# Pacing the GpSimd queue's row scatters against TensorE progress, in the attention blocks and in the expert pairs

A Trainium2 kernel in raw Bass, reviewed for correctness before it was run.

## The reference

~~~python
import numpy as np
import jax
import jax.numpy as jnp
def _softmax(x, axis=-1):
    return jax.nn.softmax(x, axis=axis)
def _gelu(x):
    return jax.nn.gelu(x, approximate=True)
def _silu(x):
    return jax.nn.silu(x)
def _sigmoid(x):
    return jax.nn.sigmoid(x)
def _layernorm(x, axis=-1, eps=1e-05):
    m = jnp.mean(x, axis=axis, keepdims=True)
    v = jnp.var(x, axis=axis, keepdims=True)
    return (x - m) / jnp.sqrt(v + eps)
def _scatter_add(tgt, idx, src, axis=0):
    return tgt.at[idx].add(src)
def _segment_sum(src, seg, n):
    return jax.ops.segment_sum(src, seg, n)
kernel_name = 'mk_xattn_ffn_d1_seqx_r8_1b0d84'
def setup_inputs(seed: int=0):
    np.random.seed(seed)
    _w = jnp.asarray
    def _rec_inputs():
        import jax
        import jax.numpy as jnp
        _rk = jax.random.key(seed)
        x = -0.0005207 + 1.001 * jax.random.normal(jax.random.fold_in(_rk, 1), (64, 64, 256), jnp.float32)
        _lenS = 64 - jax.random.randint(jax.random.fold_in(_rk, 7), (64,), 0, max(1, 64 // 4) + 1, jnp.int32)
        _lenS2 = 64 - jax.random.randint(jax.random.fold_in(_rk, 8), (64,), 0, max(1, 64 // 4) + 1, jnp.int32)
        _ctx_2048P = jax.random.normal(jax.random.fold_in(_rk, 12), (64, 16, 256), jnp.float32)
        _ctx_2048c = jax.random.dirichlet(jax.random.fold_in(_rk, 512), 0.3 * jnp.ones((16,), jnp.float32), (64, 64))
        _ctx_2048t = jnp.einsum('bsk,bkd->bsd', _ctx_2048c, _ctx_2048P)
        _ctx_2048t = _ctx_2048t * jax.lax.rsqrt(jnp.mean(jnp.square(_ctx_2048t)) + 1e-12) * 0.953939
        ctx_2048 = -5.72187e-05 + 0.999849 * (_ctx_2048t + 0.3 * jax.random.normal(jax.random.fold_in(_rk, 612), (64, 64, 256), jnp.float32))
        _validS = jnp.arange(64)[None, :] < _lenS[:, None]
        _validS2 = jnp.arange(64)[None, :] < _lenS2[:, None]
        _causal = jnp.tril(jnp.ones((64, 64), dtype=bool))
        mask_BxSx4224_bf0 = jnp.logical_not(jnp.ones((64, 64, 528), dtype=bool))
        return (x, ctx_2048, mask_BxSx4224_bf0)
    x, ctx_2048, mask_BxSx4224_bf0 = _rec_inputs()
    def _L0_xattn_setup():
        import jax, jax.numpy as jnp
        import numpy as np
        import math
        DIM = 256
        B, Q_LEN, KV_LEN = (8, 128, 512)
        key = jax.random.key(seed)
        ks = jax.random.split(key, 8)
        x = jax.random.normal(ks[0], (B, Q_LEN, DIM), dtype=jnp.float32)
        mask = jnp.zeros((B, Q_LEN, KV_LEN + Q_LEN), dtype=bool)
        k_cache = jax.random.normal(ks[1], (B, KV_LEN, DIM), dtype=jnp.float32)
        v_cache = jax.random.normal(ks[2], (B, KV_LEN, DIM), dtype=jnp.float32)
        scale = 1.0 / math.sqrt(DIM)
        wq = jax.random.normal(ks[3], (DIM, DIM), dtype=jnp.float32) * scale
        wk = jax.random.normal(ks[4], (DIM, DIM), dtype=jnp.float32) * scale
        wv = jax.random.normal(ks[5], (DIM, DIM), dtype=jnp.float32) * scale
        wo = jax.random.normal(ks[6], (DIM, DIM), dtype=jnp.float32) * scale
        return {'x': x, 'mask': mask, 'k_cache': k_cache, 'v_cache': v_cache, 'wq': wq, 'wk': wk, 'wv': wv, 'wo': wo}
    _L0_xattn_all = _L0_xattn_setup()
    _L0_xattn_in = {k: v for k, v in _L0_xattn_all.items() if k in ('wq', 'wk', 'wv', 'wo')}
    del _L0_xattn_all
    def _L0_ffn_setup():
        import jax, jax.numpy as jnp
        import numpy as np
        B, S, H = (1, 128, 256)
        E, F, FS = (32, 96, 512)
        TOP_K = 4
        SCALE = 0.02
        key = jax.random.key(seed)
        ks = jax.random.split(key, 9)
        return {'hidden_states': jax.random.normal(ks[0], (B, S, H), jnp.float32), 'router_weight': jax.random.normal(ks[1], (E, H), jnp.float32) * SCALE, 'w_gate': jax.random.normal(ks[2], (E, H, F), jnp.float32) * SCALE, 'w_up': jax.random.normal(ks[3], (E, H, F), jnp.float32) * SCALE, 'w_down': jax.random.normal(ks[4], (E, F, H), jnp.float32) * SCALE, 'sw_gate': jax.random.normal(ks[5], (H, FS), jnp.float32) * SCALE, 'sw_up': jax.random.normal(ks[6], (H, FS), jnp.float32) * SCALE, 'sw_down': jax.random.normal(ks[7], (FS, H), jnp.float32) * SCALE, 'sgate_w': jax.random.normal(ks[8], (H, 1), jnp.float32) * SCALE}
    _L0_ffn_all = _L0_ffn_setup()
    _L0_ffn_in = {k: v for k, v in _L0_ffn_all.items() if k in ('router_weight', 'w_gate', 'w_up', 'w_down', 'sw_gate', 'sw_up', 'sw_down', 'sgate_w')}
    del _L0_ffn_all
    return {'x': x, 'ctx_2048': ctx_2048, 'mask_BxSx4224_bf0': mask_BxSx4224_bf0, 'L0_xattn_wq': _L0_xattn_in['wq'], 'L0_xattn_wk': _L0_xattn_in['wk'], 'L0_xattn_wv': _L0_xattn_in['wv'], 'L0_xattn_wo': _L0_xattn_in['wo'], 'L0_ffn_router_weight': _L0_ffn_in['router_weight'], 'L0_ffn_w_gate': _L0_ffn_in['w_gate'], 'L0_ffn_w_up': _L0_ffn_in['w_up'], 'L0_ffn_w_down': _L0_ffn_in['w_down'], 'L0_ffn_sw_gate': _L0_ffn_in['sw_gate'], 'L0_ffn_sw_up': _L0_ffn_in['sw_up'], 'L0_ffn_sw_down': _L0_ffn_in['sw_down'], 'L0_ffn_sgate_w': _L0_ffn_in['sgate_w']}
def reference(x, ctx_2048, mask_BxSx4224_bf0, L0_xattn_wq, L0_xattn_wk, L0_xattn_wv, L0_xattn_wo, L0_ffn_router_weight, L0_ffn_w_gate, L0_ffn_w_up, L0_ffn_w_down, L0_ffn_sw_gate, L0_ffn_sw_up, L0_ffn_sw_down, L0_ffn_sgate_w):
    import jax
    import jax.numpy as jnp
    def _L0_xattn_ref(x, mask, k_cache, v_cache, wq, wk, wv, wo):
        import jax, jax.numpy as jnp
        import numpy as np
        import math
        DIM = 256
        B, Q_LEN, KV_LEN = (8, 128, 512)
        q = jnp.einsum('bsd,ed->bse', x, wq)
        k_new = jnp.einsum('bsd,ed->bse', x, wk)
        v_new = jnp.einsum('bsd,ed->bse', x, wv)
        k = jnp.concatenate([k_cache, k_new], axis=1)
        v = jnp.concatenate([v_cache, v_new], axis=1)
        scale = 1.0 / math.sqrt(q.shape[-1])
        scores = jnp.einsum('bqd,bkd->bqk', q, k) * scale
        attn = jax.nn.softmax(scores, axis=-1)
        out = jnp.einsum('bqk,bkd->bqd', attn, v)
        return jnp.einsum('bqd,ed->bqe', out, wo)
    def _L0_ffn_ref(hidden_states, router_weight, w_gate, w_up, w_down, sw_gate, sw_up, sw_down, sgate_w):
        import jax, jax.numpy as jnp
        import numpy as np
        B, S, H = (1, 128, 256)
        E, F, FS = (32, 96, 512)
        TOP_K = 4
        SCALE = 0.02
        b, s, h = hidden_states.shape
        x = hidden_states.reshape(-1, h)
        T = x.shape[0]
        logits = x @ router_weight.T
        probs = jax.nn.softmax(logits.astype(jnp.float32), axis=-1)
        topv, topi = jax.lax.top_k(probs, TOP_K)
        topv = topv / jnp.sum(topv, axis=-1, keepdims=True)
        topv = topv.astype(probs.dtype)
        combine = jnp.zeros((T, E), probs.dtype).at[jnp.arange(T)[:, None], topi].add(topv)
        g = jnp.einsum('th,ehf->etf', x, w_gate)
        u = jnp.einsum('th,ehf->etf', x, w_up)
        act = jax.nn.silu(g) * u
        out = jnp.einsum('te,etf,efh->th', combine, act, w_down)
        shared = jax.nn.silu(x @ sw_gate) * (x @ sw_up) @ sw_down
        out = out + jax.nn.sigmoid(x @ sgate_w) * shared
        return out.reshape(b, s, h)
    x = x + _L0_xattn_ref(_layernorm(x, axis=-1), mask_BxSx4224_bf0, ctx_2048, ctx_2048, L0_xattn_wq, L0_xattn_wk, L0_xattn_wv, L0_xattn_wo)
    x = x + _L0_ffn_ref(_layernorm(x, axis=-1), L0_ffn_router_weight, L0_ffn_w_gate, L0_ffn_w_up, L0_ffn_w_down, L0_ffn_sw_gate, L0_ffn_sw_up, L0_ffn_sw_down, L0_ffn_sgate_w)
    return x
_drawn_inputs = setup_inputs
def setup_inputs(seed=0):
    import zlib
    import numpy as np
    out = dict(_drawn_inputs(seed))
    spreads = {}
    factors = {'L0_ffn_router_weight': 8.0,
     'L0_ffn_w_gate': 8.0,
     'L0_ffn_w_up': 8.0,
     'L0_ffn_w_down': 8.0,
     'L0_ffn_sw_gate': 4.911,
     'L0_ffn_sw_up': 4.829,
     'L0_ffn_sw_down': 4.861,
     'L0_ffn_sgate_w': 8.0}
    for name, (base, spread) in spreads.items():
        noise = np.random.default_rng([zlib.crc32(name.encode()), seed]).standard_normal(out[name].shape)
        drawn = base * np.exp(spread * noise) if base else spread * noise
        out[name] = jnp.asarray(drawn.astype(out[name].dtype))
    for name, factor in factors.items():
        out[name] = (out[name] * factor).astype(out[name].dtype)
    return out
~~~

## The kernel before

This version passed the check below.

Parts that the change does not touch are left out, as marked.

~~~python
from contextlib import ExitStack
import numpy as np
import concourse.bass as bass
from concourse import mybir
ALU = mybir.AluOpType
ACT = mybir.ActivationFunctionType
AXIS = mybir.AxisListType
F32 = mybir.dt.float32
F32R = mybir.dt.float32r
BF16 = mybir.dt.bfloat16
F16 = mybir.dt.float16
I32 = mybir.dt.int32
U32 = mybir.dt.uint32
P = 128
D = 256
DC = D // P
SEQ = 64
EXPERTS = 32
TOP = 4
F = 96
FS = 512
QUARTER = 32
EPS = 1e-5
SCALE = 1.0 / 16.0
ROW = D + 3 * TOP
RING = 6
BLOCK_SCATTERS = 2 * TOP
def build_xattn_moe(nc, x, ctx_t, wq_t, wk_t, wv, wo_t, router_t, w_gate_up, w_down,
# ... lines 29 to 35 left out
    columns = whole_tiles + 4 * mixed_tiles
    pairs = slot_tiles // 2
    groups = tokens // 512
    GT = 4
    FB = FS // P
    EARLY = 4
    SENT_A_STEP = 8
    SPLIT_FROM = 8
    HEADS = 4
    DOWNS = 4
    YR = 4
    FIRST_MIXED = 3
    LEAD = 2 * FIRST_MIXED
    assert blocks >= RING and pairs % 4 == 0 and tokens * TOP == tiles * P * TOP
    assert whole_tiles == LEAD + 3 * mixed_tiles + 2 and EARLY * 512 >= 4 * 2 * DC * F
    x_v = x.rearrange("(t p) d -> p t d", p=P)
    ctx_t_v = ctx_t.rearrange("(c p) t -> p c t", p=P)
# ... lines 53 to 55 left out
    with ExitStack() as stack:
        def sb(name, shape, dt=F32):
            return stack.enter_context(nc.sbuf_tensor(name, shape, dt))
        def sem(name):
            return stack.enter_context(nc.semaphore(name))
        def under(*parts):
            with ExitStack() as passing:
                return [passing.enter_context(nc.sbuf_tensor(name, [P, words], dt))
# ... lines 64 to 178 left out
        psum = [stack.enter_context(nc.psum_tensor(f"bank{i}", [P, 512], F32)) for i in range(8)]
# ... lines 180 to 194 left out
        LAST_ORDER = ((0, 0), (0, 2), (1, 0), (1, 2), (0, 1), (0, 3), (1, 1), (1, 3),
                      *((f, t) for t in range(GT) for f in range(2, FB)))
        drain_gates, drain_ups, drain_sums = (b_k, b_t), (b_v, b_s), (b_o, b_q)
        S = {n: sem(n) for n in (
            "consts", "dve_consts", "no_rows", "shared_w", "expert_w", "down_w",
            "x_stats", "x_moments", "log_ready", "rstd_ready", "xn_ready", "xnt_psum", "xnt_ready", "xnt_lo_ready",
            "w_hi_ready", "w_lo_ready", "wvo_psum", "ctxt_hi_ready", "ctxt_lo_ready", "c_psum", "c_ready",
            "q_psum", "qt_ready", "k_psum", "kt_ready", "v_psum", "v_ready",
            "scores_psum", "negmax_ready", "probs_ready", "probst_psum", "probst_ready",
            "o_psum", "rinv_ready", "attended",
            "h_stats_s", "h_moments_s", "hn_ready", "hnt_psum", "hnt_ready",
            "logits_psum", "logits_ready", "numbered", "named_ready", "breath", "top_val_ready", "top_idx_ready",
            "top_diff_ready", "top_exp_ready", "top_sum_ready", "top_inv_ready", "weights_ready",
            "onehot_ready", "chosen_ready", "taken_ready", "pos_psum", "pos_read", "slot_ready",
            "count_psum", "ends_psum", "table_psum", "route_dve", "route_act", "tables_ready",
            "turned_psum", "gt_ready", "worked_psum", "gate_e_ready", "act_e_ready",
            "act_et_ready", "down_ready",
            "gu_copied", "rounded", "ws_hi_ready", "ws_lo_ready", "hn_hi_ready", "hn_lo_ready", "dn_copied_act", "dn_copied_dve",
# ... lines 213 to 222 left out
        AMID, BEHIND = groups, EARLY
        POOL_CONSTS = 16
        IDENT_MADE = 5
        WARMING = 16
        GATED = 2 * GT
        DVE_CONSTS = 2
        MARK = {"padded": 7, "ends": 11, "from": 30, "gate_den": 32}
# ... lines 230 to 252 left out
        def mixed(pair):
            return (pair - FIRST_MIXED) % 2 == 0 and 0 <= (pair - FIRST_MIXED) // 2 < mixed_tiles
        def mixed_until(pair):
            return min(max((pair - FIRST_MIXED) // 2 + 1, 0), mixed_tiles)
        def column_of(pair):
            return 2 * pair + 3 * mixed_until(pair - 1)
        def turned(pair):
            return pair + 4
        def worked(pair):
            return pair + 5 if pair >= 0 else 0
        def tile_loads(pair):
# ... lines 264 to 268 left out
        TURNS = ((0, 0, 0, 2), (1, 1, 1, 2), (1, 1, 1, 2), (1, 1, 1, 1))
        assert len(TURNS) == groups - BEHIND and sum(map(sum, TURNS)) == tiles // 2
        def weighed_by(g, f):
            done = sum(map(sum, TURNS[:max(g - BEHIND, 0)]))
# ... lines 273 to 278 left out
        def _(sp):
# ... lines 280 to 296 left out
            for n in range(-2, blocks):
# ... lines 298 to 314 left out
                if n >= 0:
                    for part, made in enumerate(("q_psum", "k_psum", "v_psum")):
                        wait(sp, made, min(n + 2, blocks))
                        e = 3 * (n - HEADS - 1) + part
                        if 0 <= e < EXPERTS:
                            load_expert(e)
                    if there(n + 4):
                        wait(sp, "scores_psum", n + 2)
                        load_x(n + 4)
            for e in range(3 * (blocks - HEADS - 1), EXPERTS):
                load_expert(e)
            sp.wait_ge(S["o_psum"], blocks)
            sp.wait_ge(S["su_psum"], 2 * FB)
            sp.dma_start(w_dn, w_down).then_inc(S["down_w"], 16)
            sp.wait_ge(S["tables_ready"], 5)
            for u in range(RING):
                sp.wait_ge(rows_sent[u], 16 * BLOCK_SCATTERS * len(range(u, blocks, RING)))
            for pair in range(pairs):
                u = pair % RING
                first, size = column_of(pair), QUARTER if mixed(pair) else P
                _, at = nc.values_load_multi_w_load_instructions(
                    tile_row[0:1, first:first + (5 if mixed(pair) else 2)], engines=[mybir.EngineType.SP],
                    min_val=0, max_val=EXPERTS * tokens - size,
                    skip_runtime_bounds_check_because="a tile's first row is a row of an expert's "
                                                      "region, at most its count less a tile on")
                wait(sp, "turned_psum", pair - RING + 1)
                wait(sp, "back_ready", (pair - RING) // 2 + 1)
                for q in range(P // size):
                    sp.dma_start(loaded[size * q:size * q + size, u, 0, :].bitcast(F32), sent[bass.ds(at[q], size), :]) \
                        .then_inc(tile_in[u], 16)
                sp.dma_start(loaded[:, u, 1, :].bitcast(F32), sent[bass.ds(at[P // size], P), :]).then_inc(tile_in[u], 16)
            sp.wait_ge(S["worked_psum"], worked(pairs - 1))
            for u in range(DOWNS):
                sp.wait_ge(down_sent[u], 32 * (pairs // DOWNS))
            for i in range(tiles // 2):
                wait(sp, "pick_step", i - YR + 1)
                sp.dma_start(picked[i % YR], returned_v[:, 2 * i:2 * i + 2, :, :]) \
                    .then_inc(picked_in[i % YR], 16)
            sp.wait_ge(S["pick_step"], tiles // 2)
            for t in range(tiles - GT, tiles):
                sp.wait_ge(S["shared_added"], t + 1)
                sp.dma_start(out_v[:, t, :], tile_of(t)).then_inc(S["out_done"], 16)
            sp.wait_ge(S["out_done"], 16 * (groups - 1 + GT))
        @block.gpsimd
        def _(pool):
            c = S["consts"]
            pool.memset(ident[:, :], 0.0).then_inc(c, 1)
            pool.memset(before[:, :], 1.0).then_inc(c, 1)
            pool.memset(upto[:, :], 1.0).then_inc(c, 1)
            pool.memset(no_row, 0.0).then_inc(c, 1)
            pool.wait_ge(c, 4)
            pool.affine_select(out=ident[:, :], in_=ident[:, :], compare_op=ALU.not_equal, fill=1.0,
                               base=0, pattern=[[-1, P]], channel_multiplier=1).then_inc(c, 1)
            pool.affine_select(out=before[:, :], in_=before[:, :], compare_op=ALU.is_ge, fill=0.0,
                               base=-1, pattern=[[1, P]], channel_multiplier=-1).then_inc(c, 1)
            pool.affine_select(out=upto[:, :], in_=upto[:, :], compare_op=ALU.is_ge, fill=0.0,
                               base=0, pattern=[[1, EXPERTS]], channel_multiplier=-1).then_inc(c, 1)
            pool.iota(iota_e[:, :], [[1, EXPERTS]], base=0, channel_multiplier=0,
                      allow_small_or_imprecise_dtypes=True).then_inc(c, 1)
            pool.iota(place_no[:, :, :], [[P * TOP, tiles], [1, TOP]], base=P * slot_tiles, channel_multiplier=TOP,
                      allow_small_or_imprecise_dtypes=True).then_inc(c, 1)
            pool.iota(taken[0][:, 0, :], [[tokens // P, EXPERTS]], base=0, channel_multiplier=0,
                      allow_small_or_imprecise_dtypes=True).then_inc(c, 1)
            pool.memset(ones_h[:, :], 1.0).then_inc(c, 1)
            pool.iota(slot_no[:, :], [[P, slot_tiles]], base=0, channel_multiplier=1,
                      allow_small_or_imprecise_dtypes=True).then_inc(c, 1)
            pool.iota(region[:, :], [[0, 1]], base=0, channel_multiplier=tokens,
                      allow_small_or_imprecise_dtypes=True).then_inc(c, 1)
            pool.iota(lane[:, :], [[0, 1]], base=0, channel_multiplier=1,
                      allow_small_or_imprecise_dtypes=True).then_inc(c, 1)
            pool.iota(lanes_after[:, :], [[0, 1]], base=P - 1, channel_multiplier=-1,
                      allow_small_or_imprecise_dtypes=True).then_inc(c, 1)
            pool.memset(ones_e[:, :], 1.0).then_inc(c, 1)
            pool.wait_ge(c, POOL_CONSTS)
            sends = [(b, j, k) for b in range(blocks) for j in range(2) for k in range(TOP)]
            sent_now = [0]
            breaths = [0]
            def send():
                b, j, k = sends[sent_now[0]]
                sent_now[0] += 1
                u = b % RING
                if b == 0:
                    pool.wait_ge(S["no_rows"], 16 * HEADS)
                wait(pool, "numbered", b + 1)
                wait(pool, "named_ready", b + 1)
                wait(pool, "weights_ready", b + 1)
                wait(pool, "slot_ready", b + 1)
                pool.indirect_dma_start(
                    out=sent,
                    out_offset=bass.IndirectOffsetOnAxis(ap=slot[:, 2 * b + j, k:k + 1], axis=0),
                    in_=rows[:, u, j, :], in_offset=None).then_inc(rows_sent[u], 16)
            def breathe(times):
                for _ in range(times):
                    wait(pool, "breath", breaths[0] - len(pause) + 1)
                    pool.memset(pause[breaths[0] % len(pause)][:, :], 0.0).then_inc(S["breath"], 1)
                    breaths[0] += 1
            def may_send(n):
                return sent_now[0] < len(sends) and sends[sent_now[0]][0] <= n
            for n in range(-2, blocks + 4):
                for turn in range(SENT_A_STEP):
                    if may_send(n - 6 if turn < 4 else n - 5):
                        send()
                        if n > blocks:
                            breathe(1)
            while sent_now[0] < len(sends):
                send()
                breathe(3)
            for pair in range(pairs):
                u = pair % DOWNS
                wait(pool, "back_ready", pair // 2 + 1)
                wait(pool, "down_ready", pair + 1)
                for s in range(2):
                    t = 2 * pair + s
                    pool.indirect_dma_start(
                        out=returned,
                        out_offset=bass.IndirectOffsetOnAxis(ap=back[:, t:t + 1], axis=0),
                        in_=down_e[u][:, s, :], in_offset=None).then_inc(down_sent[u], 16)
        @block.scalar
        def _(act):
            load_weight(act, 3)
            load_weight(act, 0)
            act.preload_act_table_set("natural_log_exp_and_others")
            act.wait_ge(S["consts"], IDENT_MADE)
            act.copy(ident_r[:, :], ident[:, :]).then_inc(S["rounded"], 1)
            act.copy(xn_r.rearrange("p j (c q) -> p (j c) q", c=DC),
                     ident[:, :].unsqueeze(1).broadcast_to([P, 2 * DC, P])).then_inc(S["rounded"], 1)
            act.copy(probs_r, ident[:, :].unsqueeze(1).broadcast_to([P, 2, P])).then_inc(S["rounded"], 1)
            def weight_hi(n):
                act.wait_ge(w_in[n], 16)
                act.copy(w_hi[n], w_att[n]).then_inc(S["w_hi_ready"], 1)
            def product_hi():
                act.wait_ge(S["wvo_psum"], 1)
                act.copy(w_hi[2].rearrange("p c e -> p (c e)"), b_o[:, :]).then_inc(S["w_hi_ready"], 1)
            def shared_silu(g, f):
                wait(act, "shared_psum", sums_until(g))
                wait(act, "sg_psum", FB * g + f + 1)
                act.activation(act_t[:, f, :], gate_banks[f % 2][:, :], ACT.Silu) \
                    .then_inc(S["silu_ready"], 1)
            def drain_silu(part):
                wait(act, "sg_psum", part + 1)
                act.activation(act_t[:, part % FB, :], drain_gates[part % 2][:, :], ACT.Silu) \
                    .then_inc(S["silu_ready"], 1)
            def split_ws_hi(n):
                if n == 0:
                    act.wait_ge(S["shared_w"], 16 * (DC + 1))
                piece = slice(FS * (n % 2), FS * (n % 2) + FS)
                act.copy(ws_hi[:, n // 2, piece], ws_gu[:, n // 2, piece]).then_inc(S["ws_hi_ready"], 1)
            def split_hn_hi(g):
                wait(act, "hnt_ready", 2 * g + 2)
                wait(act, "su_psum", hi_free(g))
                if g == EARLY + 2:
                    wait(act, "top_idx_ready", blocks)
                if g == 1:
                    wait(act, "scores_psum", blocks)
                    wait(act, "ctxt_lo_ready", blocks)
                act.copy(hi_of(g), group_of(hnt, g)).then_inc(S["hn_hi_ready"], 1)
            def inverse_roots(n):
                first, last = (0 if there(n + 2) else 1), (2 if there(n - 2) else 1)
                if first < last:
                    wait(act, "x_moments", min(n + 3, blocks))
                    wait(act, "h_moments_s", n - 1)
                    act.activation(log_var[:, 2 * first:2 * last].rearrange("p (w j) -> p w j", j=2),
                                   both_moments[:, first:last, :, 1], ACT.Ln, bias=eps[:, :]) \
                        .then_inc(S["log_ready"], 1)
                    wait(act, "log_ready", n + 3)
                    wait(act, "xn_ready", min(n + 2, blocks))
                    wait(act, "hn_ready", n - 2)
                    act.activation(rstd[:, 2 * first:2 * last], log_var[:, 2 * first:2 * last], ACT.Exp,
                                   scale=-0.5).then_inc(S["rstd_ready"], 1)
            load_weight(act, 4)
            act.wait_ge(S["dve_consts"], DVE_CONSTS)
            inverse_roots(-2)
            weight_hi(0)
            def number(b):
                wait(act, "hn_ready", b + 1)
                act.copy(rows[:, b % RING, :, D + 2 * TOP:ROW], place_no[:, 2 * b:2 * b + 2, :]) \
                    .then_inc(S["numbered"], 1)
            def name(b):
                wait(act, "top_idx_ready", b + 1)
                act.activation(rows[:, b % RING, :, D:D + TOP], top_idx[b % 2][:, :, 0:TOP].bitcast(I32),
                               ACT.Identity, bias=one[:, :]).then_inc(S["named_ready"], 1)
            def top_exps(b):
                wait(act, "top_diff_ready", b + 1)
                act.activation(top_exp[:, b % 2, :, :], top_exp[:, b % 2, :, :], ACT.Exp) \
                    .then_inc(S["top_exp_ready"], 1)
            for n in range(-1, blocks + 4):
                if there(n - 1):
                    b = n - 1
                    wait(act, "v_psum", b + 1)
                    for h in range(2):
                        last = act.copy(values[b % 2][SEQ:P, h::2, :],
                                        b_v[SEQ * h:SEQ * h + SEQ, :].rearrange("p (j d) -> p j d", j=2))
                    last.then_inc(S["v_ready"], 1)
                if there(n - 4):
                    b = n - 4
                    wait(act, "logits_psum", b + 1)
                    wait(act, "pos_psum", b)
                    act.copy(logits[:, 2 * b:2 * b + 2, :], logit_view).then_inc(S["logits_ready"], 1)
                if there(n - 1):
                    b = n - 1
                    wait(act, "rinv_ready", b - 1)
                    wait(act, "negmax_ready", b + 1)
                    for j in range(2):
                        last = act.activation(probs[:, j, :, :], scores[:, j, :, :], ACT.Exp,
                                              bias=negmax[:, j:j + 1], accum_out=rowsum[b % 2][:, j:j + 1])
                    last.then_inc(S["probs_ready"], 1)
                if there(n - 4):
                    number(n - 4)
                    name(n - 4)
                if there(n - 1):
                    b = n - 1
                    wait(act, "c_psum", b + 1)
                    for h in range(2):
                        last = act.copy(values[b % 2][0:SEQ, h::2, :],
# ... lines 529 to 534 left out
                if there(n):
                    wait(act, "k_psum", n + 1)
                    act.copy(kt.rearrange("p c t -> p (c t)"), b_k[:, :]).then_inc(S["kt_ready"], 1)
                if there(n - 1):
# ... lines 539 to 541 left out
                if there(n):
                    act.wait_ge(ctxt_in[n % 2], 16 * (n // 2 + 1))
                    wait(act, "c_psum", n)
                    act.copy(ctxt_hi, ctxt_sb[n % 2]).then_inc(S["ctxt_hi_ready"], 1)
                if there(n - 3):
# ... lines 547 to 564 left out
                if there(n + 1):
                    wait(act, "v_psum", n + 1)
                    wait(act, "xnt_psum", n + 2)
                    act.copy(xnt_hi.rearrange("p c t -> p (c t)"), b_t[:, :]).then_inc(S["xnt_ready"], 1)
                    if n == -1:
# ... lines 570 to 594 left out
            def copy_gate_up(pair, first=0, end=4):
                if pair == FIRST_MIXED:
                    act.wait_ge(S["su_psum"], FB * (EARLY - 1))
                    act.wait_ge(S["expert_w"], 16 * EXPERTS)
                wait(act, "worked_psum", pair - 1 if pair > FIRST_MIXED else 0)
                for q in range(first, end):
                    last = act.copy(gu_copy[:, q, :, :],
# ... lines 602 to 605 left out
            for g in range(2, EARLY):
                for f in range(FB):
                    shared_silu(g, f)
                    if g == EARLY - 1 and f == 0:
                        act.wait_ge(S["tables_ready"], 9)
                        experts_to_copy(FIRST_MIXED)
                    if g == EARLY - 1 and f in (1, 2):
                        copy_gate_up(FIRST_MIXED, 2 * f - 2, 2 * f)
                split_hn_hi(g + 1)
            split_hn_hi(EARLY + 1)
            split_hn_hi(EARLY + 2)
            def expert_gt(pair):
                wait(act, "worked_psum", pair - 1)
                wait(act, "turned_psum", pair + 1)
                act.copy(gt[pair % 2].rearrange("p s c q -> p (s c q)"), gt_banks[pair % 2][:, :]) \
                    .then_inc(S["gt_ready"], 1)
            def expert_silu(pair):
                wait(act, "turned_psum", turned(pair - 2) if pair > 1 else 0)
                wait(act, "worked_psum", pair + 1)
                act.activation(act_e[pair % 2], gu_views[pair % 2][:, :, 0:F], ACT.Silu) \
                    .then_inc(S["gate_e_ready"], 1)
            def copy_down(pair):
                if pair == FIRST_MIXED:
                    act.wait_ge(S["down_w"], 16)
                wait(act, "worked_psum", worked(pair - 2) if pair > FIRST_MIXED else 0)
                for q in (2, 3):
                    last = act.copy(dn_copy[:, q, :], w_dn[:, bass.ds(copied_e[pair][q], 1), :]
# ... lines 633 to 636 left out
            expert_gt(1)
            for pair in range(pairs):
                expert_silu(pair)
                if mixed(pair + 2) and pair + 2 > FIRST_MIXED:
                    copy_gate_up(pair + 2)
                if pair + 2 < pairs:
                    expert_gt(pair + 2)
                if mixed(pair + 3) and pair > 0 and (pair + 3 - FIRST_MIXED) % 4 == 0:
                    experts_to_copy(pair + 3)
                if mixed(pair - 2):
                    copy_down(pair - 2)
                k = unit_after(pair - 1)
                if k is not None and k < 2 * FB and k % 2 == 0:
                    wait(act, "sg_psum", FB * AMID + k // 2 + 1)
                    act.activation(act_t[:, k // 2, :], b_s[:, :], ACT.Silu).then_inc(S["silu_ready"], 1)
# ... lines 652 to 657 left out
            for g in range(BEHIND, groups):
                for f in range(FB):
                    shared_silu(g, f)
                    if g == BEHIND and f == FB - 1:
                        split_hn_hi(EARLY + 3)
                    if f == FB - 2:
# ... lines 664 to 670 left out
        def _(pe):
# ... lines 672 to 678 left out
            def three_products(out_view, column, stationary, moving, late_sem=None, count=0):
                terms = [(0, 0), (0, 1), (1, 0)] if column else [(0, 0), (1, 0), (0, 1)]
                for n, (s_part, m_part) in enumerate(terms):
                    if n == 2 and late_sem is not None:
                        wait(pe, late_sem, count)
                    for c in range(DC):
                        last = pe.matmul(out_view, stationary(s_part, c), moving(m_part, c),
                                         start=(n == 0 and c == 0), stop=(n == 2 and c == DC - 1))
                return last
            def shared_products(g, f, bank, first_column, done):
                at = first_column + P * f
                first = f == 0 and first_column == 0
                if first and g == 0:
                    pe.wait_ge(S["ws_lo_ready"], 2 * DC)
                if first:
# ... lines 694 to 708 left out
            def last_down(g):
                wait(pe, "shared_added", GT * g)
                for f, t in LAST_ORDER:
                    wait(pe, "shared_act", FB * g + (FB - 1 if t % 2 and f < FB - 1 else f + 1))
                    last = pe.matmul(last_banks[t][:, 0:256], act_t[:, f, P * t:P * t + P], ws_d[:, f, :],
                                     start=(f == 0), stop=(f == FB - 1))
                    if f == FB - 1:
                        last.then_inc(S["shared_psum"], 1)
            def shared_down(g, behind={}):
                wait(pe, "shared_added", GT * g)
                for f in range(FB):
                    wait(pe, "shared_act", FB * g + f + 1)
                    for t in range(GT):
                        last = pe.matmul(sum_banks[t // 2][:, 256 * (t % 2):256 * (t % 2) + 256],
                                         act_t[:, f, P * t:P * t + P], ws_d[:, f, :],
                                         start=(f == 0 and t % 2 == 0),
                                         stop=(f == FB - 1 and t % 2 == 1))
                    if f == FB - 1:
                        last.then_inc(S["shared_psum"], 1)
                    if f in behind:
                        behind[f]()
            def drain_down(g):
                for f in range(FB):
                    wait(pe, "shared_act", FB * g + f + 1)
                    for t in range(GT):
                        last = pe.matmul(drain_sums[t // 2][:, 256 * (t % 2):256 * (t % 2) + 256],
                                         act_t[:, f, P * t:P * t + P], ws_d[:, f, :],
                                         start=(f == 0 and t % 2 == 0),
                                         stop=(f == FB - 1 and t % 2 == 1))
                last.then_inc(S["shared_psum"], 1)
            def weights_product(m):
# ... lines 740 to 754 left out
            for n in range(-1, blocks + 4):
                if there(n - 1):
# ... lines 757 to 761 left out
                    for j in range(2):
                        last = three_products(
# ... lines 764 to 766 left out
                            "ctxt_lo_ready", b + 1)
                    last.then_inc(S["c_psum"], 1)
                if there(n):
                    wait(pe, "hnt_ready", n - 3)
# ... lines 771 to 780 left out
                if there(n):
                    wait(pe, "kt_ready", n)
                    projection(n, 1, b_k, "k_psum")
                if there(n - 1):
                    wait(pe, "probs_ready", n)
# ... lines 786 to 820 left out
                if there(n + 1):
# ... lines 822 to 829 left out
                    for c in range(DC):
                        for j in range(2):
                            at = 256 * c + P * j
                            last = pe.transpose(b_t[:, at:at + P].bitcast(F32R),
                                                xn_r[:, j, P * c:P * c + P], ident_r[:, :])
                    last.then_inc(S["xnt_psum"], 1)
                    if b == 0:
                        weights_product(1).then_inc(S["wvo_psum"], 1)
# ... lines 838 to 852 left out
                if there(n - 1):
# ... lines 854 to 861 left out
                    for j in range(2):
                        for h in range(2):
                            part = slice(SEQ * h, SEQ * h + SEQ)
                            last = pe.matmul(b_o[part, 256 * j:256 * j + 256], probst[:, j, part],
                                             values[u][:, 2 * j + h, :], start=True, stop=True,
                                             tile_position=(0, SEQ * h))
                    last.then_inc(S["o_psum"], 1)
                if there(n - 3):
                    b = n - 3
# ... lines 871 to 923 left out
            for g in range(2, EARLY):
                for f in range(FB):
                    if g == 2 and f == 1:
                        pe.wait_ge(S["route_dve"], MARK["ends"])
                    shared_gate_up(g, f)
                    if g == 2 and f == 1:
                        token_tables()
                shared_down(g, {2: first_transposes} if g == EARLY - 1 else {})
# ... lines 932 to 941 left out
            def expert_up(pair, e, signalled=False):
# ... lines 943 to 945 left out
                for s in (1, 0):
                    if s == 0 and mixed(pair):
                        wait(pe, "gu_copied", mixed_until(pair))
                    for c in range(DC):
                        if s == 0 and mixed(pair):
                            for q in range(4):
                                last = pe.matmul(view[quarter(q), 0, :], rows_t[:, 0, c, quarter(q)],
# ... lines 953 to 959 left out
                if signalled:
                    last.then_inc(S["worked_psum"], 1)
            def expert_act_transpose(pair):
                wait(pe, "act_e_ready", pair + 1)
# ... lines 964 to 968 left out
            def expert_down(pair, e):
# ... lines 970 to 975 left out
                for s in range(2):
                    if s == 0 and mixed(pair):
                        for q in range(4):
                            pe.matmul(bank[quarter(q), 0:D], act[:, 0, quarter(q)], dn_copy[:, q, :],
                                      start=True, stop=True, tile_position=(0, QUARTER * q))
                    else:
                        last = pe.matmul(bank[:, D * s:D * s + D], act[:, s, :],
                                         w_dn[:, bass.ds(e[s - 2 + len(e)], 1), :].rearrange("p e d -> p (e d)"),
                                         start=True, stop=True)
                last.then_inc(S["worked_psum"], 1)
            def shared_unit(k):
                g, f, t = AMID, k // 2, k - 2 * FB
# ... lines 988 to 1003 left out
            expert_up(0, e[0], signalled=True)
            for pair in range(pairs):
                ahead = pair + 2 < pairs
                if ahead:
                    e.append(experts_of(pair + 2))
# ... lines 1009 to 1011 left out
                if pair > 0:
                    expert_act_transpose(pair - 1)
                if pair + 1 < pairs:
                    expert_up(pair + 1, e[pair + 1], signalled=pair <= 2)
                if pair > 2:
                    expert_down(pair - 3, e[pair - 3])
                if unit_after(pair) is not None:
                    shared_unit(unit_after(pair))
            expert_act_transpose(pairs - 1)
            expert_down(pairs - 3, e[pairs - 3])
            pe.wait_ge(S["shared_added"], GT * BEHIND)
            shared_gate(BEHIND, 0)
            expert_down(pairs - 2, e[pairs - 2])
            wait(pe, "act_et_ready", pairs)
            shared_gate(BEHIND, 1)
            expert_down(pairs - 1, e[pairs - 1])
            shared_up(BEHIND, 0)
            pe.wait_ge(S["down_ready"], pairs - 1)
            shared_up(BEHIND, 1)
            pe.wait_ge(S["down_ready"], pairs)
            for g in range(BEHIND, groups):
                for f in range(2 if g == BEHIND else 0, FB):
# ... lines 1034 to 1039 left out
        def _(dve):
# ... lines 1041 to 1123 left out
            for n in range(-2, blocks + 5):
# ... lines 1125 to 1187 left out
                if there(n - 2):
                    b = n - 2
                    wait(dve, "o_psum", b + 1)
                    wait(dve, "rinv_ready", b + 1)
                    for j in range(2):
# ... lines 1193 to 1196 left out
                if there(n - 5):
                    b = n - 5
                    wait(dve, "pos_read", b + 1)
                    with nc.allow_low_precision(reason="one whole number and zeros"):
                        dve.tensor_reduce(slot[:, 2 * b:2 * b + 2, :], slot_prod[:, :, :, :], AXIS.X,
                                          ALU.add).then_inc(S["slot_ready"], 1)
# ... lines 1203 to 1207 left out
                if there(n + 1):
                    if n == -1:
                        dve.wait_ge(S["rounded"], 3)
                    wait(dve, "xnt_psum", n + 1)
                    wait(dve, "rstd_ready", roots_until(n - 1))
                    normalize(n + 1, moments, 0, xn, "xn_ready")
# ... lines 1214 to 1234 left out
                if there(n - 4):
                    b = n - 4
                    wait(dve, "onehot_ready", b + 1)
                    with nc.allow_low_precision(reason="sums of 0 and 1, exact in float16"):
                        dve.tensor_reduce(chosen[b % 2][:, :, :],
                                          onehot[:, :, :, :].rearrange("p t k e -> p t e k"),
# ... lines 1241 to 1401 left out
            def expert_act_copy(pair):
                wait(dve, "worked_psum", worked(pair - 3))
                wait(dve, "turned_psum", turned(pair))
                dve.tensor_copy(act_et[pair % 3].rearrange("p s q -> p (s q)"),
                                act_banks[pair % 2][0:F, 0:2 * P]) \
                    .then_inc(S["act_et_ready"], 1)
            def expert_down_copy(pair):
                u = pair % DOWNS
                if pair >= DOWNS:
                    dve.wait_ge(down_sent[u], 32 * (pair // DOWNS))
                wait(dve, "worked_psum", worked(pair))
                wait(dve, "back_to_ready", pair // 2 + 1)
                for s in range(2):
# ... lines 1415 to 1460 left out
            def copy_down(pair):
                if pair == FIRST_MIXED:
                    dve.wait_ge(S["down_w"], 16)
                wait(dve, "worked_psum", worked(pair - 2) if pair > FIRST_MIXED else 0)
                for q in (0, 1):
                    last = dve.tensor_copy(dn_copy[:, q, :], w_dn[:, bass.ds(copied_e[pair][q], 1), :]
                                           .rearrange("f e d -> f (e d)"))
                last.then_inc(S["dn_copied_dve"], 1)
            for pair in range(pairs):
                expert_act(pair)
                if pair % 2 == 0:
# ... lines 1472 to 1485 left out
                k = unit_after(pair - 1)
                if k is not None and k < 2 * FB and k % 2 == 1:
                    f = k // 2
                    wait(dve, "silu_ready", FB * AMID + f + 1)
                    wait(dve, "su_psum", FB * AMID + f + 1)
                    dve.tensor_tensor(act_t[:, f, :], b_s[:, :], act_t[:, f, :], ALU.mult) \
                        .then_inc(S["shared_act"], 1)
                if k is not None and k >= 2 * FB:
                    unit_add(k - 2 * FB)
            expert_down_copy(pairs - 4)
            expert_act_copy(pairs - 1)
            expert_down_copy(pairs - 3)
            expert_down_copy(pairs - 2)
            expert_down_copy(pairs - 1)
            def fold(i, g):
                wait(dve, "shared_added", GT * g)
# ... lines 1502 to 1522 left out
_OUT = ((64, 64, 256), "float32")
def kernel(x, ctx_2048, mask_BxSx4224_bf0, L0_xattn_wq, L0_xattn_wk, L0_xattn_wv, L0_xattn_wo,
# ... lines 1525 to 1551 left out
    args = {name: nc.dram_tensor(name, a.shape, mybir.dt.from_np(a.dtype), kind="ExternalInput").ap()
            for name, a in arrays.items()}
    tokens = xs.shape[0]
    sent = nc.dram_tensor("sent", (EXPERTS * tokens + P, ROW), F32, kind="Internal").ap()
    returned = nc.dram_tensor("returned", (2 * tokens * TOP + EXPERTS * P, width), F32, kind="Internal").ap()
    out = nc.dram_tensor("out", (tokens, width), F32, kind="ExternalOutput").ap()
# ... lines 1558 to 1561 left out
~~~

## The change

The GpSimd queue issues the indirect scatters that send token rows to their experts and later return the experts' outputs. The change spreads those scatters over each block by tying every second one to a TensorE milestone of the same loop step: the context scores, the K projection, the transposed input and the attention output. In the expert phase it holds the second scatter of a pair until TensorE has finished the next pair's down product. Data flow, buffers and the order of the scatters stay the same; only their issue times move.

~~~diff
--- before.py
+++ after.py
@@ -412,8 +412,11 @@
                 return sent_now[0] < len(sends) and sends[sent_now[0]][0] <= n
             for n in range(-2, blocks + 4):
                 for turn in range(SENT_A_STEP):
                     if may_send(n - 6 if turn < 4 else n - 5):
+                        if turn % 2 == 0 and 0 < n < blocks:
+                            wait(pool, ("c_psum", "k_psum", "xnt_psum", "o_psum")[turn // 2],
+                                 (n, n + 1, n + 2, n)[turn // 2])
                         send()
                         if n > blocks:
                             breathe(1)
             while sent_now[0] < len(sends):
@@ -424,8 +427,10 @@
                 wait(pool, "back_ready", pair // 2 + 1)
                 wait(pool, "down_ready", pair + 1)
                 for s in range(2):
                     t = 2 * pair + s
+                    if s == 1 and pair + 1 < pairs:
+                        wait(pool, "worked_psum", worked(pair + 1))
                     pool.indirect_dma_start(
                         out=returned,
                         out_offset=bass.IndirectOffsetOnAxis(ap=back[:, t:t + 1], axis=0),
                         in_=down_e[u][:, s, :], in_offset=None).then_inc(down_sent[u], 16)
~~~

## The check

The check is the build for the chip, then a run in the instruction-level simulator with its race detector on. The run must end, and the outputs must be finite and agree with the reference within bounds. The ways it can end:

A. it passes
B. a data race: two accesses to the same memory (SBUF, PSUM or DRAM) that nothing orders, a PSUM bank conflict among them
C. a semaphore race: a wait that different increments can meet, or an increment or clear that is not ordered with a wait and can change what the wait sees
D. deadlock or hang: instructions wait on each other for ever, whether the build finds the cycle, the simulator stops, or the run times out
E. NaN or inf turns up in an output or on the way
F. wrong values: finite, but they differ from the reference by more than the check allows
G. a read of memory that was never written or still holds another tile's data, or an access out of bounds
H. the build refuses the kernel: no space, an operand or instruction that the hardware rules do not allow, or a check of the builder such as low-precision accumulation
I. the chip stops the program with an error

## The review, before the run

The change adds only waits on the GpSimd queue. It adds no write, no increment and no buffer. Every ordering of the earlier version still holds, so a new data race or a wrong value is unlikely. The risk is a wait whose count never arrives, or a cycle through the scatter queue.

**Sizes.** There are 64·64 = 4096 tokens, so `groups = tokens // 512` is 8. `sum(map(sum, TURNS)) == tiles // 2` gives 16, so tiles is 32. A block covers two tiles (`slot[:, 2 * b + j, ...]`), so blocks is 16. There are 16·2·4 = 128 sends.

**Expert-phase wait.** `worked(pair)` is pair + 5. TensorE increments `worked_psum` for the ups of pairs 0 to 3 (`signalled=True`, then `signalled=pair <= 2`), then once per `expert_down`. The total is pairs + 4.
- The largest new wait is at pair = pairs − 2, for `worked(pairs - 1)` = pairs + 4. It is reachable, and SP already waits for the same value.
- Cycle check: `expert_down_copy(p)` waits on `down_sent` of pair p − 4. That pair's second scatter now waits for the down product of pair p − 3. Of VectorE's work, TensorE needs only earlier work for that product. No cycle is visible.

**Block-phase waits, reachability.** They are guarded by `0 < n < blocks`, so n can reach 15. `may_send` allows sends from n = 5. Each later n sends the second half of block n − 6 and the first half of block n − 5. Each semaphore's total against its largest wait:
- `c_psum`: one increment per block under `there(n - 1)`. The largest wait is 15 of 16. Safe.
- `k_psum`: one per block under `there(n)`. The largest wait is n + 1 = 16 of 16. Safe.
- `o_psum`: one per block under `there(n - 1)`. The largest wait is 15 of 16. Safe.
- `xnt_psum`: one per block under `there(n + 1)`, from n = −1. After TensorE's step n it equals n + 2 only while block n + 1 exists. Its last increment is at n = 14, where it reaches 16. At n = 15 the pool asks for n + 2 = 17.

**Does the n = 15 wait execute?** By the end of n = 14 the pool has sent blocks 0 to 8 and half of block 9, which is 76 sends. Turns 0 to 3 of n = 15 finish block 9, making 80. At turn 4, `may_send(10)` is true, turn is even and 0 < 15 < 16, so the code reaches `wait(pool, "xnt_psum", 17)`.

**Could something else supply the value or clamp it?**
- `wait` is not shown, but its callers clamp by hand: `wait(sp, made, min(n + 2, blocks))` and `wait(act, "x_moments", min(n + 3, blocks))`. That suggests it only skips non-positive counts.
- ScalarE waits `xnt_psum` for n + 2 only inside `there(n + 1)`, and VectorE waits n + 1 there. Both fit exactly one increment per block, so an extra increment is improbable.

**Consequence.** The GpSimd queue stops before send 81. `rows_sent` for the slots of blocks 10 to 15 never reaches its total. SP then stays at `sp.wait_ge(rows_sent[u], ...)` and never loads expert tiles. TensorE and the engines behind it run dry. Nothing downstream can release the pool.

**Earlier steps.** At n = 14 the wait is 16 of 16 and is met. For the ring of 6, block b is fully sent during pool step b + 6, after `k_psum` reaches b + 7. Its slot is next needed for block b + 6, whose rows come after its attention, at a later step. The pacing should not lock the ring.

**Other points.** The waited semaphores are incremented by TensorE alone, in program order, so the waits bring no semaphore ambiguity. Shapes, dtypes, PSUM use and numerics are unchanged.

The place that deserves the least trust is the `xnt_psum` entry of the tuple `(n, n + 1, n + 2, n)` under the guard `n < blocks`.

Chances: A 5%, B 1%, C 1%, D 91%, E 0%, F 1%, G 0%, H 1%, I 0%.

Forecast: D.

## The result

The version deadlocked.

~~~text
DeadlockException: Deadlock detected!
simulate(): machine quiescent with 45 timeline(s) still parked — deadlock:
  core 0 I-14373: parked on SemWait { wait: SyncWait { sync_type: semaphore, id: 187, ant_name: Some("shared_psum"), wait_mode: sem_ge_imm, wait_value: Some(4), wait_reg: None }, receive_overhead_ns: 7 }
  core 0 I-14374: parked on DeviceAcquire { device: Engine { engine: DVE, component: WAIT_STAGE }, role: OTHER, parts: DeviceParts { mask: 65535, mode: 0 } }
  core 0 I-14375: parked on DeviceAcquire { device: Engine { engine: DVE, component: WAIT_STAGE }, role: OTHER, parts: DeviceParts { mask: 65535, mode: 0 } }
  core 0 I-14376: parked on DeviceAcquire { device: Engine { engine: DVE, component: WAIT_STAGE }, role: OTHER, parts: DeviceParts { mask: 65535, mode: 0 } }
  core 0 I-14378: parked on DeviceAcquire { device: Engine { engine: DVE, component: WAIT_STAGE }, role: OTHER, parts: DeviceParts { mask: 65535, mode: 0 } }
  core 0 I-14380: parked on DeviceAcquire { device: Engine { engine: DVE, component: WAIT_STAGE }, role: OTHER, parts: DeviceParts { mask: 65535, mode: 0 } }
  core 0 I-235: parked on SemWait { wait: SyncWait { sync_type: semaphore, id: 203, ant_name: Some("rows_sent0"), wait_mode: sem_ge_imm, wait_value: Some(384), wait_reg: None }, receive_overhead_ns: 0 }
  core 0 I-2730: parked on SemWait { wait: SyncWait { sync_type: semaphore, id: 111, ant_name: Some("xnt_psum"), wait_mode: sem_ge_imm, wait_value: Some(17), wait_reg: None }, receive_overhead_ns: 8 }
  core 0 I-4593: parked on SemWait { wait: SyncWait { sync_type: semaphore, id: 164, ant_name: Some("turned_psum"), wait_mode: sem_ge_imm, wait_value: Some(1), wait_reg: None }, receive_overhead_ns: 8 }
  core 0 I-4595: parked on DeviceAcquire { device: Engine { engine: Activation, component: WAIT_STAGE }, role: OTHER, parts: DeviceParts { mask: 65535, mode: 0 } }
  core 0 I-4597: parked on DeviceAcquire { device: Engine { engine: Activation, component: WAIT_STAGE }, role: OTHER, parts: DeviceParts { mask: 65535, mode: 0 } }
  core 0 I-4599: parked on DeviceAcquire { device: Engine { engine: Activation, component: WAIT_STAGE }, role: OTHER, parts: DeviceParts { mask: 65535, mode: 0 } }
  core 0 I-8902: parked on DeviceAcquire { device: Engine { engine: PE, component: WAIT_STAGE }, role: OTHER, parts: DeviceParts { mask: 65535, mode: 0 } }
  core 0 I-8902: parked on SemWait { wait: SyncWait { sync_type: semaphore, id: 209, ant_name: Some("tile_in0"), wait_mode: sem_ge_imm, wait_value: Some(32), wait_reg: None }, receive_overhead_ns: 29 }
[cut]
~~~

## The repair

A later version passed the same check. Against the failing version:

~~~diff
--- before.py
+++ after.py
@@ -409,19 +409,19 @@
                     pool.memset(pause[breaths[0] % len(pause)][:, :], 0.0).then_inc(S["breath"], 1)
                     breaths[0] += 1
             def may_send(n):
                 return sent_now[0] < len(sends) and sends[sent_now[0]][0] <= n
             for n in range(-2, blocks + 4):
                 for turn in range(SENT_A_STEP):
                     if may_send(n - 6 if turn < 4 else n - 5):
                         if turn % 2 == 0 and 0 < n < blocks:
                             wait(pool, ("c_psum", "k_psum", "xnt_psum", "o_psum")[turn // 2],
-                                 (n, n + 1, n + 2, n)[turn // 2])
+                                 (n, n + 1, min(n + 2, blocks), n)[turn // 2])
                         send()
                         if n > blocks:
                             breathe(1)
             while sent_now[0] < len(sends):
                 send()
                 breathe(3)
             for pair in range(pairs):
                 u = pair % DOWNS
                 wait(pool, "back_ready", pair // 2 + 1)
~~~

## Why

**The fault.** The new guard lets a wait ask for more than its semaphore ever reaches. The lines are

`if turn % 2 == 0 and 0 < n < blocks:`
`(n, n + 1, n + 2, n)[turn // 2])`

With 4096 tokens in blocks of two 128-row tiles, `blocks` is 16, so the guard admits n = 15. At turn 4 the pair is `"xnt_psum"` and n + 2 = 17. TensorE's visible increment of `xnt_psum` stands under `if there(n + 1):`, once per block. It reaches 16 at step n = 14, and step 15 adds nothing. The message names exactly this count: `ant_name: Some("xnt_psum")`, `wait_value: Some(17)`.

**When the queue reaches it.** Sends start at n = 5 with four, and each later step issues eight. After n = 14 that is 4 + 9·8 = 76. Turns 0 to 3 of n = 15 bring it to 80, which completes blocks 0 to 9. The wait stands before send 81, the first of block 10.

**How the stop spreads.** There is no ring of engines waiting on each other here. The root is one count that no instruction can supply. The rest queue up behind it:

- The GpSimd wait comes in its block loop, before the sends of blocks 10 to 15.
- SP, after its block loop, waits at `sp.wait_ge(rows_sent[u], ...)`. For u = 0 the blocks are 0, 6 and 12, so the target is 3·8·16 = 384. Block 12 is never sent, so the semaphore can reach only 256. The message shows `rows_sent0` with 384. SP therefore never gets to the tile loads that follow.
- TensorE waits on `tile_in0` for 32. This equals the two loads of the unmixed pair 0, which stand after SP's wait.
- The wait on `turned_psum` for 1 fits `expert_gt`, which waits for pair + 1.
- The wait on `shared_psum` for 4 fits TensorE stopping inside `shared_down` of the fourth group. There `{2: first_transposes}` comes before the last f and its increment. The body of `first_transposes` is left out, so this link is consistent with the message but not proven.

The attention blocks themselves can finish. Rows for blocks 10 to 15 reuse the slots of blocks 4 to 9, which have been sent.

**The repair.** The single changed line is `min(n + 2, blocks)`. At n = 15 it asks for 16, which step 14 has already supplied. For every smaller n the value is as before. This cures the fault and does not merely silence the check, because the wait only paces the issue of the scatters. The data order of each send still rests on the waits for `numbered`, `named_ready`, `weights_ready` and `slot_ready` inside `send()`. What is lost at n = 15 is pacing against a product that does not exist.

The other three entries stay within 16: `c_psum` asks for at most 15, `k_psum` 16 and `o_psum` 15. The second hunk of the change, the `worked_psum` wait in the expert pairs, has nothing to do with the deadlock. The repaired version keeps it unaltered and passes.

**Not settled.** The body of `wait` is left out, but the value 17 in the message shows that it did not clamp the count. The list of parked timelines is cut, so the remaining ones cannot be read. Whether the pacing saves time is shown by nothing above. Ending the guard one step earlier for this entry alone would also avoid the wait; not run.

## On a chip

The fault would hang a chip too, since no instruction in the printed code raises `xnt_psum` to 17 and the GpSimd queue cannot go past that wait to its later scatters. The Trainium skill's page "Debugging Trainium Hangs" lists unsatisfiable semaphore waits among the causes of kernel hangs and says an execute that outlives its limit ends in `NRT_TIMEOUT` or status 1204; a chip run is not run here.

## The review in hindsight

The review named the cause, the trip and the letter. The deciding step was to set each semaphore's total beside its largest wait at the last admitted trip: "At n = 15 the pool asks for n + 2 = 17", against one increment per block under `there(n + 1)`. It then proved that the trip really reaches the wait by counting 76 and then 80 sends, and it used `wait(sp, made, min(n + 2, blocks))` as evidence that the helper does not clamp. The message confirms the 17, and also the stop of SP on `rows_sent`.

It also cleared the `worked_psum` wait by counting pairs + 4 increments against a largest wait of pairs + 4. The repaired version, which keeps that wait and passes, agrees.

One small slip stands in the description of the change, not in the review, and does not touch the verdict. The description calls the `c_psum` milestone "the context scores", but ScalarE's wait on `c_psum` comes before a copy into `values[b % 2][0:SEQ, ...]`, so it is the context's value product. The scores have their own semaphore, `scores_psum`.

## What to carry to other kernels

When a wait is added with a count computed from a loop index, compare its largest value, at the last trip the guard admits, with the semaphore's total number of increments. In a software pipeline each stage runs under its own shifted bound, so one guard need not fit semaphores raised by different stages: here `n < blocks` suited three of the four and overran the stage that runs one step ahead. A wait meant only for pacing can still stop the whole kernel, so clamp it to the total, as waits on SP and ScalarE do here, and still check that the instructions that raise the semaphore do not themselves depend on what the waiting queue issues behind that wait.
